# Bilinear field-pair interactions over gathered embeddings, followed by a three-layer network

A Trainium2 kernel in raw Bass, and a series of changes to it. Each change is traced through the code, then its result is given.

The kernel walks 256 tiles in 128 groups of two, and `plan` builds one list `steps` that the tensor, scalar, vector and gpsimd blocks all follow in the same order. The sync block streams 32 slices of the pair kernel through three `k_raw` slots; scalar rounds each into `k_hi`, and vector (below `POOL_FROM`) or gpsimd writes the remainder into `k_lo`, in rings of eight. Embeddings are gathered or picked by one-hot matmuls, stored as high and low parts in `x_split`, and multiplied on the tensor engine into `t_ps`. Vector multiplies each group by `partner` into the `prod` ring, and `reduce` sums those products into `sum_ps`, which scalar saves per window before the final layers reuse the ring buffers. Explicit semaphores carry every ordering between engines.

## The inputs

The reference program's inputs, by name, type and shape:

~~~text
dense_ctx: float32 [512, 16]
ids: int32 [512, 32]
tbl_0: float32 [1250, 64]
tbl_1: float32 [1250, 64]
tbl_2: float32 [12500, 64]
tbl_3: float32 [1250, 64]
tbl_4: float32 [12500, 64]
tbl_5: float32 [1250, 64]
tbl_6: float32 [12500, 64]
tbl_7: float32 [1250, 64]
tbl_8: float32 [1000, 64]
tbl_9: float32 [12500, 64]
tbl_10: float32 [125000, 64]
tbl_11: float32 [1250, 64]
tbl_12: float32 [1250, 64]
tbl_13: float32 [12500, 64]
tbl_14: float32 [12500, 64]
tbl_15: float32 [125000, 64]
tbl_16: float32 [1250, 64]
tbl_17: float32 [1000, 64]
tbl_18: float32 [1250, 64]
tbl_19: float32 [125000, 64]
tbl_20: float32 [1250, 64]
tbl_21: float32 [1000, 64]
tbl_22: float32 [1250, 64]
tbl_23: float32 [12500, 64]
tbl_24: float32 [1250, 64]
tbl_25: float32 [1250, 64]
tbl_26: float32 [1250, 64]
tbl_27: float32 [1250, 64]
tbl_28: float32 [1250, 64]
tbl_29: float32 [1250, 64]
tbl_30: float32 [1250, 64]
tbl_31: float32 [1250, 64]
W_top1: float32 [272, 512]
b_top1: float32 [512]
W_top2: float32 [512, 256]
b_top2: float32 [256]
W_top3: float32 [256, 1]
L0_rec_kernel: float32 [64, 496, 64]
L0_rec_W: float32 [256, 496]
L0_rec_b: float32 [256]
~~~

## The kernel

This version passes the check below.

~~~python
from contextlib import ExitStack
import concourse.bass as bass
from concourse import mybir
F32 = mybir.dt.float32
F32R = mybir.dt.float32r
U32 = mybir.dt.uint32
I32 = mybir.dt.int32
ALU = mybir.AluOpType
ACT = mybir.ActivationFunctionType
P = 128
BATCH = 512
FIELDS = 32
EMB = 64
D1 = 256
CTX = 16
H1, H2 = 512, 256
BT = BATCH // P
CHUNKS = FIELDS // 2
CHUNK_ORDER = list(range(CHUNKS))
FIELD = [2 * k + f for k in CHUNK_ORDER for f in range(2)]
ONE_HOT = (0, )
FIELDS_FIRST = [0, 1]
V_ROWS = 125
SPLITS_FIRST = 1
OH_RING = 4
TILES = [(c, i) for c in range(CHUNKS) for i in range(2 * c + 1)]
NT = len(TILES)
GROUPS = NT // 2
COLS = 4
SLOTS = 16
WIN = COLS * SLOTS
WINS = NT // WIN
KS = 8
SLICES = NT // KS
K_RAW = 3
K_RING = 8
POOL_FROM = 10
EARLY = 3
VECTOR_LEAD = 24
POOL_LEAD = 40
T_RING = 3
LEAD = 4
E_RING = 3
G_RING = 4
LATE = SLICES - 8
CTX_ROWS = 96
PROD_RING = 4
def pair_index(i, j):
    return i * FIELDS - i * (i + 1) // 2 + (j - i - 1)
GATHERED = [c for c in range(CHUNKS) if c not in ONE_HOT]
FIELDS_ORDER = FIELDS_FIRST + [c for c in range(CHUNKS) if c not in FIELDS_FIRST]
def last_group(c):
    return ((c + 1) ** 2 - 1) // 2
def plan():
    steps, slices, chunks = [], 0, 0
    for g in range(GROUPS):
        room = (2 * g - KS) // KS + K_RING
        while chunks < CHUNKS and (chunks < len(FIELDS_FIRST) or
                                   chunks * chunks - min(LEAD, max(0, 2 * chunks - 2)) <= 2 * g + 1):
            early = EARLY * (chunks - 1) // 2 if chunks >= len(FIELDS_FIRST) else SPLITS_FIRST if chunks else 0
            while slices < min(POOL_FROM, room, early):
                steps.append(("split", slices))
                slices += 1
            c = FIELDS_ORDER[chunks]
            steps.append(("one_hot" if c in ONE_HOT else "fields", c))
            chunks += 1
        while slices < SLICES and KS * slices <= 2 * g + 1 + KS:
            steps.append(("split", slices))
            slices += 1
        steps.append(("group", g))
        lead = VECTOR_LEAD if slices < POOL_FROM else POOL_LEAD
        if g % 4 == 3 and slices < min(SLICES, room, (2 * g + lead) // KS):
            steps.append(("split", slices))
            slices += 1
    return steps
def build(nc, ids, ids_t, iota, pick, tables, kern, w_pairs, b_int, ctx_rows, w_ctx_rows, w1, b1, w2, b2, w3, ident, selector, out):
    steps = plan()
    with ExitStack() as ctx:
        def sb(name, shape, dt=F32):
            return ctx.enter_context(nc.sbuf_tensor(name, shape, dt))
        def sem(name):
            return ctx.enter_context(nc.semaphore(name))
        ids_sb = sb("ids_sb", [P, BT, FIELDS], U32)
        gathered = sb("gathered", [P, G_RING, BT, 2 * EMB])
        table_raw = sb("table_raw", [V_ROWS, 2, 10 * EMB])
        table_split = sb("table_split", [V_ROWS, 2, 10, 2 * EMB], F32R)
        one_hot = sb("one_hot", [V_ROWS, OH_RING, BATCH], F32R)
        iota_sb = sb("iota_sb", list(iota.shape))
        pick_sb = sb("pick_sb", [P, 3 * EMB], F32R)
        x_split = sb("x_split", [P, FIELDS, BATCH], F32R)
        partner = sb("partner", [P, E_RING, BATCH])
        k_raw = sb("k_raw", [P, K_RAW, KS * P])
        k_hi = sb("k_hi", [P, K_RING, KS, P], F32R)
        k_lo = sb("k_lo", [P, K_RING, KS, P], F32R)
        prod = sb("prod", [P, PROD_RING, 2, BATCH])
        pair_sums = sb("pair_sums", [P, WINS, BATCH])
        ids_raw, ids_f = pair_sums[0:V_ROWS, 0:2].bitcast(I32), pair_sums[0:V_ROWS, 2:4]
        ident_sb = sb("ident_sb", [P, P])
        sel_sb = sb("sel_sb", [P, 2 * 32 - 2])
        w_pairs_raw = k_raw[:, 0, :].rearrange("p (w n) -> p w n", n=D1)
        ctx_split = sb("ctx_split", [CTX_ROWS, BATCH], F32R)
        w_ctx_split = sb("w_ctx_split", [CTX_ROWS, H1], F32R)
        w1_sb = gathered[:, 0:2].rearrange("p r t n -> p (r t n)").rearrange("p (k n) -> p k n", n=H1)
        w2_sb = gathered[:, 2:4].rearrange("p r t n -> p (r t n)").rearrange("p (k n) -> p k n", n=H2)
        w3_sb = sb("w3_sb", [P, H2 // P])
        b_int_sb = sb("b_int_sb", [P, D1 // P])
        b1_sb = sb("b1_sb", [P, H1 // P])
        b2_sb = sb("b2_sb", [P, H2 // P])
        h1_sb = prod[:, 0:2].rearrange("p a b n -> p (a b) n")
        h2_sb, y_sb = prod[:, 2], prod[0:1, 3, 0]
        pick_raw = prod[:, 2, 0, 0:3 * EMB]
        ctx_raw, w_ctx_raw = prod[0:CTX_ROWS, 3, 0], prod[0:CTX_ROWS, 3, 1]
        def late(s, n):
            return [k[:, s % K_RING].rearrange("p k m -> p (k m)").rearrange("p (a n) -> p a n", n=n)
                    for k in (k_hi, k_lo)]
        w1_hi, w1_lo = late(LATE, H1)
        wp_hi, wp_lo = late(LATE + 1, D1)
        sums_hi, sums_lo = zip(*(late(LATE + 2 + k, BATCH) for k in range(2)))
        z_hi, z_lo = late(LATE + 4, BATCH)
        t_ps = ctx.enter_context(nc.psum_tensor("t_ps", [P, T_RING, 2, BATCH], F32))
        tp_ps = ctx.enter_context(nc.psum_tensor("tp_ps", [P, BATCH], F32))
        sum_ps = ctx.enter_context(nc.psum_tensor("sum_ps", [P, BATCH], F32))
        ids_in = sem("ids_in")
        ident_in = sem("ident_in")
        top_in = sem("top_in")
        ctx_in = sem("ctx_in")
        pick_in = sem("pick_in")
        iota_in = sem("iota_in")
        pick_ready = sem("pick_ready")
        ctx_rounded = sem("ctx_rounded")
        ctx_ready = sem("ctx_ready")
        late_rounded = sem("late_rounded")
        late_ready = sem("late_ready")
        last_rounded = sem("last_rounded")
        last_ready = sem("last_ready")
        z_rounded = sem("z_rounded")
        late_in = sem("late_in")
        raw_in = [sem(f"raw_in{r}") for r in range(K_RAW)]
        rows_in = [sem(f"rows_in{r}") for r in range(G_RING)]
        k_rounded = sem("k_rounded")
        k_ready_v = sem("k_ready_v")
        k_ready_p = sem("k_ready_p")
        def wait_split(engine, s):
            if s < POOL_FROM:
                engine.wait_ge(k_ready_v, s + 1)
            else:
                engine.wait_ge(k_ready_p, s - POOL_FROM + 1)
        turned = sem("turned")
        table_in = [sem(f"table_in{k}") for k in range(2)]
        table_rounded = sem("table_rounded")
        table_ready = sem("table_ready")
        one_hot_ready = sem("one_hot_ready")
        one_hot_used = sem("one_hot_used")
        rows_picked = sem("rows_picked")
        x_kept = sem("x_kept")
        small, before = [], 0
        for c in [c for c in FIELDS_ORDER if c in ONE_HOT]:
            for f in range(2):
                per = tables[FIELD[2 * c + f]].shape[0] // V_ROWS
                small.append((FIELD[2 * c + f], per, 0 if per == 10 else 10, before))
                before += per
        def small_of(c, f):
            return 2 * [c for c in FIELDS_ORDER if c in ONE_HOT].index(c) + f
        def load_small(engine, k):
            field, per, _, _ = small[k]
            if k >= 2:
                engine.wait_ge(table_ready, k - 1)
            engine.dma_start(table_raw[:, k % 2, 0:per * EMB],
                             tables[field].rearrange("(p r) e -> p (r e)", r=per)).then_inc(table_in[k % 2], 16)
            engine.dma_start(ids_raw[:, k % 2, :], ids_t[field:field + 1, :].broadcast_to([V_ROWS, BATCH])
                             ).then_inc(table_in[k % 2], 16)
        def wait_bank(engine, c):
            k = FIELDS_ORDER.index(c)
            if k >= 1:
                last = FIELDS_ORDER[k - 1]
                if last in ONE_HOT:
                    engine.wait_ge(partner_ready, k)
                else:
                    engine.wait_ge(high_ready, 2 * GATHERED.index(last) + 2)
        def wait_x(engine, c):
            gathered_by = len([a for a in GATHERED if a <= c])
            picked_by = len([a for a in ONE_HOT if a <= c])
            if gathered_by:
                engine.wait_ge(low_ready, 2 * gathered_by)
            if picked_by:
                engine.wait_ge(x_kept, 2 * picked_by)
        high_ready = sem("high_ready")
        low_ready = sem("low_ready")
        partner_ready = sem("partner_ready")
        t_ready = sem("t_ready")
        prod_ready = sem("prod_ready")
        prod_used = sem("prod_used")
        window_kept = sem("window_kept")
        z_done = sem("z_done")
        z_kept = sem("z_kept")
        h1_done = sem("h1_done")
        h1_kept_a = sem("h1_kept_a")
        h1_kept_v = sem("h1_kept_v")
        h2_done = sem("h2_done")
        h2_kept_a = sem("h2_kept_a")
        h2_kept_v = sem("h2_kept_v")
        y_done = sem("y_done")
        y_kept = sem("y_kept")
        stored = sem("stored")
        block = ctx.enter_context(nc.Block())
        TOP = [
               (w3_sb[:], w3), (b_int_sb[:], b_int), (b1_sb[:], b1), (b2_sb[:], b2)]
        n_top = 16 * len(TOP)
        def late_splits():
            yield w1_hi, w1_lo, w1_sb
            yield wp_hi, wp_lo, w_pairs_raw
            yield sums_hi[0], sums_lo[0], pair_sums[:, 0:2]
            yield sums_hi[1][:, 0:1], sums_lo[1][:, 0:1], pair_sums[:, 2:3]
        @block.sync
        def _(sp):
            sp.dma_start(ids_sb[:], ids.bitcast(U32).rearrange("(t p) f -> p t f", p=P)).then_inc(ids_in, 16)
            def load_slice(s):
                if s >= K_RAW:
                    wait_split(sp, s - K_RAW)
                for half in range(2):
                    sp.dma_start(k_raw[half * EMB:(half + 1) * EMB, s % K_RAW, :],
                                 kern[:, s * KS * P:(s + 1) * KS * P]).then_inc(raw_in[s % K_RAW], 16)
            load_small(sp, 0)
            sp.dma_start(iota_sb[:], iota).then_inc(iota_in, 16)
            load_small(sp, 1)
            sp.dma_start(ident_sb[:], ident).then_inc(ident_in, 16)
            sp.dma_start(sel_sb[:], selector).then_inc(ident_in, 16)
            sp.dma_start(ctx_raw, ctx_rows).then_inc(ctx_in, 16)
            sp.dma_start(w_ctx_raw, w_ctx_rows).then_inc(ctx_in, 16)
            sp.dma_start(pick_raw, pick).then_inc(pick_in, 16)
            for s in range(SLICES):
                load_slice(s)
                if s == K_RING:
                    for dst, src in TOP:
                        sp.dma_start(dst, src).then_inc(top_in, 16)
            wait_split(sp, SLICES - 1)
            sp.dma_start(w_pairs_raw, w_pairs).then_inc(late_in, 16)
            sp.wait_ge(turned, len(GATHERED))
            sp.dma_start(w1_sb, w1[0:D1].rearrange("(k p) n -> p k n", p=P)).then_inc(late_in, 16)
            sp.dma_start(w2_sb, w2.rearrange("(k p) n -> p k n", p=P)).then_inc(late_in, 16)
            sp.wait_ge(y_kept, 1)
            sp.dma_start(out.rearrange("b a -> a b"), y_sb).then_inc(stored, 16)
            sp.wait_ge(stored, 16)
        @block.gpsimd
        def _(pool):
            pool.wait_ge(ids_in, 16)
            def gather(n):
                if n >= G_RING:
                    pool.wait_ge(turned, n - G_RING + 1)
                for f in range(2):
                    field = FIELD[2 * GATHERED[n] + f]
                    for t in range(BT):
                        pool.indirect_dma_start(
                            gathered[:, n % G_RING, t, f * EMB:(f + 1) * EMB], None, tables[field],
                            bass.IndirectOffsetOnAxis(ap=ids_sb[:, t, field:field + 1], axis=0),
                        ).then_inc(rows_in[n % G_RING], 16)
            for n in range(G_RING - 1):
                gather(n)
            for kind, n in steps:
                if kind == "fields" and GATHERED.index(n) + G_RING - 1 < len(GATHERED):
                    gather(GATHERED.index(n) + G_RING - 1)
                if kind == "split" and n >= POOL_FROM:
                    pool.wait_ge(k_rounded, n + 1)
                    hi = k_hi[:, n % K_RING].rearrange("p k m -> p (k m)")
                    lo = k_lo[:, n % K_RING].rearrange("p k m -> p (k m)")
                    pool.tensor_tensor(lo, k_raw[:, n % K_RAW, :], hi.bitcast(F32), ALU.subtract).then_inc(k_ready_p, 1)
            for n, (hi, lo, whole) in enumerate(late_splits()):
                pool.wait_ge(late_rounded, n + 1)
                pool.tensor_tensor(lo, whole, hi.bitcast(F32), ALU.subtract).then_inc(late_ready, 1)
        @block.tensor
        def _(pe):
            def turn(c):
                n = GATHERED.index(c)
                if n == 0:
                    pe.wait_ge(ident_in, 32)
                pe.wait_ge(rows_in[n % G_RING], 2 * BT * 16 * (n // G_RING + 1))
                wait_bank(pe, c)
                for t in range(BT):
                    mm = pe.transpose(tp_ps[:, t * P:(t + 1) * P], gathered[:, n % G_RING, t], ident_sb[:])
                mm.then_inc(turned, 1)
            def pick_rows(c):
                wait_bank(pe, c)
                for f in range(2):
                    k = small_of(c, f)
                    _, per, _, first = small[k]
                    pe.wait_ge(table_ready, k + 1)
                    if f == 1:
                        pe.wait_ge(x_kept, k)
                    for r in range(per):
                        pe.wait_ge(one_hot_ready, first + r + 1)
                        pe.matmul(tp_ps[:], table_split[:, k % 2, r, :], one_hot[:, (first + r) % OH_RING, :],
                                  start=(r == 0), stop=(r == per - 1)).then_inc(one_hot_used, 1)
                pe.wait_ge(x_kept, k + 1)
                if k == 1:
                    pe.wait_ge(pick_ready, 1)
                pe.matmul(tp_ps[:], pick_sb[:, EMB:3 * EMB], x_split[:, 2 * c, :], start=True, stop=False)
                pe.matmul(tp_ps[:], pick_sb[:, 0:2 * EMB], x_split[:, 2 * c + 1, :], start=False,
                          stop=True).then_inc(rows_picked, 1)
            def products(g):
                if g >= T_RING:
                    pe.wait_ge(prod_ready, g - T_RING + 1)
                for h in range(2):
                    t = 2 * g + h
                    c, i = TILES[t]
                    s, k = t // KS, t % KS
                    if t % KS == 0:
                        wait_split(pe, s)
                    if i == 0 or (i == 1 and h == 0):
                        wait_x(pe, c)
                    pe.matmul(t_ps[:, g % T_RING, h, :], k_hi[:, s % K_RING, k, :], x_split[:, i, :], start=True, stop=False)
                    mm = pe.matmul(t_ps[:, g % T_RING, h, :], k_lo[:, s % K_RING, k, :], x_split[:, i, :],
                                   start=False, stop=True)
                mm.then_inc(t_ready, 1)
            def reduce(q):
                w, k = q // SLOTS, q % SLOTS
                pe.wait_ge(prod_ready, 2 * q + 2)
                if k == 0 and w >= 1:
                    pe.wait_ge(window_kept, w)
                for j in range(COLS):
                    t = COLS * q + j
                    mm = pe.matmul(sum_ps[32 * j:32 * j + 32, :], sel_sb[:, 30 - 2 * k:62 - 2 * k],
                                   prod[:, (t // 2) % PROD_RING, t % 2, :], start=(k == 0), stop=(k == SLOTS - 1),
                                   tile_position=(0, 32 * j))
                mm.then_inc(prod_used, 1)
            for kind, n in steps:
                if kind == "fields":
                    turn(n)
                if kind == "one_hot":
                    pick_rows(n)
                if kind == "group":
                    products(n)
                    if n % 2 == 1 and n >= 3:
                        reduce((n - 3) // 2)
            def three(out, w_hi, w_lo, x_hi, x_lo, start, stop):
                pe.matmul(out, w_hi, x_hi, start=start, stop=False)
                pe.matmul(out, w_hi, x_lo, start=False, stop=False)
                return pe.matmul(out, w_lo, x_hi, start=False, stop=stop)
            z_ps = t_ps[:, (GROUPS - 3) % T_RING]
            def z_windows(windows):
                for m in range(D1 // P):
                    for w in windows:
                        cols = slice(m * P, (m + 1) * P)
                        mm = three(z_ps[:, m, :], wp_hi[:, w, cols], wp_lo[:, w, cols], sums_hi[w // 2][:, w % 2, :],
                                   sums_lo[w // 2][:, w % 2, :], start=(w == 0), stop=(w == WINS - 1))
                    if w == WINS - 1:
                        mm.then_inc(z_done, 1)
            pe.wait_ge(late_ready, 4)
            pe.wait_ge(prod_ready, GROUPS - 2)
            z_windows(range(WINS - 1))
            reduce(GROUPS // 2 - 1)
            h1_ps = [t_ps[:, g % T_RING, h, :] for g in (GROUPS - 2, GROUPS - 1) for h in range(2)]
            pe.wait_ge(ctx_ready, 2)
            for n in range(H1 // P):
                pe.matmul(h1_ps[n], w_ctx_split[:, n * P:(n + 1) * P], ctx_split[:], start=True, stop=False)
            pe.wait_ge(last_ready, 1)
            z_windows([WINS - 1])
            for n, m in [(0, 0), (1, 0), (0, 1), (1, 1), (2, 0), (2, 1), (3, 0), (3, 1)]:
                if n == 0:
                    pe.wait_ge(z_kept, m + 1)
                cols = slice(n * P, (n + 1) * P)
                mm = three(h1_ps[n], w1_hi[:, m, cols], w1_lo[:, m, cols], z_hi[:, m, :], z_lo[:, m, :],
                           start=False, stop=(m == 1))
                if m == 1:
                    mm.then_inc(h1_done, 1)
            h2_ps = [tp_ps[:], sum_ps[:]]
            for m in range(H1 // P):
                pe.wait_ge(h1_kept_a if m % 2 == 0 else h1_kept_v, m // 2 + 1)
                for n in range(H2 // P):
                    mm = pe.matmul(h2_ps[n], w2_sb[:, m, n * P:(n + 1) * P], h1_sb[:, m, :],
                                   start=(m == 0), stop=(m == H1 // P - 1))
                    if m == H1 // P - 1:
                        mm.then_inc(h2_done, 1)
            for m in range(H2 // P):
                pe.wait_ge(h2_kept_a if m == 0 else h2_kept_v, 1)
                mm = pe.matmul(z_ps[0:1, 0, :], w3_sb[:, m:m + 1], h2_sb[:, m, :], start=(m == 0),
                               stop=(m == H2 // P - 1))
            mm.then_inc(y_done, 1)
        @block.scalar
        def _(act):
            def keep_window(w):
                act.wait_ge(prod_used, SLOTS * (w + 1))
                act.copy(pair_sums[:, w, :], sum_ps[:]).then_inc(window_kept, 1)
            def round_small(k):
                _, per, _, _ = small[k]
                act.wait_ge(table_in[k % 2], 32 * (k // 2 + 1))
                act.copy(ids_f[:, k % 2, :], ids_raw[:, k % 2, :])
                act.copy(table_split[:, k % 2, 0:per, 0:EMB],
                         table_raw[:, k % 2, 0:per * EMB].rearrange("p (r e) -> p r e", e=EMB)
                         ).then_inc(table_rounded, 1)
            for k in range(min(2, len(small))):
                round_small(k)
            if len(small) > 2:
                load_small(act, 2)
            act.wait_ge(pick_in, 16)
            act.copy(pick_sb[:], pick_raw).then_inc(pick_ready, 1)
            act.wait_ge(ctx_in, 32)
            act.copy(ctx_split[:], ctx_raw).then_inc(ctx_rounded, 1)
            act.copy(w_ctx_split[:], w_ctx_raw).then_inc(ctx_rounded, 1)
            for kind, n in steps:
                if kind == "split":
                    act.wait_ge(raw_in[n % K_RAW], 32 * (n // K_RAW + 1))
                    if n >= K_RING:
                        act.wait_ge(t_ready, (n - K_RING + 1) * KS // 2)
                    act.copy(k_hi[:, n % K_RING].rearrange("p k m -> p (k m)"), k_raw[:, n % K_RAW, :]).then_inc(k_rounded, 1)
                if kind == "one_hot":
                    for f in range(2):
                        k = small_of(n, f)
                        act.wait_ge(one_hot_used, small[k][3] + small[k][1])
                        act.copy(x_split[:, 2 * n + f, :], tp_ps[:]).then_inc(x_kept, 1)
                        if k + 2 < len(small):
                            round_small(k + 2)
                            if k + 3 < len(small) and k + 3 >= 3:
                                load_small(act, k + 3)
                    act.wait_ge(rows_picked, small_of(n, 1) // 2 + 1)
                if kind == "fields":
                    act.wait_ge(turned, GATHERED.index(n) + 1)
                if kind in ("fields", "one_hot"):
                    if n >= E_RING:
                        act.wait_ge(prod_ready, last_group(n - E_RING) + 1)
                    act.copy(partner[:, n % E_RING, :], tp_ps[:]).then_inc(partner_ready, 1)
                if kind == "fields":
                    for f in range(2):
                        rows = slice(f * EMB, (f + 1) * EMB)
                        act.copy(x_split[rows, 2 * n + f, :], tp_ps[rows, :]).then_inc(high_ready, 1)
                if kind == "group" and n % 2 == 1 and n >= 3 and (n - 3) // 2 % SLOTS == SLOTS - 1 and n < GROUPS - 1:
                    keep_window((n - 3) // 2 // SLOTS)
                if kind == "group" and n == LATE * KS // 2 + 20:
                    act.wait_ge(late_in, 48)
                    act.wait_ge(top_in, n_top)
                    act.wait_ge(t_ready, (LATE + 5) * KS // 2)
                    for hi, _, whole in late_splits():
                        act.copy(hi, whole).then_inc(late_rounded, 1)
            act.wait_ge(prod_used, SLOTS * WINS)
            act.copy(sums_hi[1][:, 1, :], sum_ps[:]).then_inc(last_rounded, 1)
            for m in range(2):
                act.wait_ge(z_done, m + 1)
                act.activation(z_hi[:, m, :], t_ps[:, (GROUPS - 3) % T_RING, m, :], ACT.Identity,
                               bias=b_int_sb[:, m:m + 1]).then_inc(z_rounded, 1)
            for m in (0, 2):
                act.wait_ge(h1_done, m + 1)
                act.activation(h1_sb[:, m, :], t_ps[:, (GROUPS - 2 + m // 2) % T_RING, m % 2, :], ACT.Relu,
                               bias=b1_sb[:, m:m + 1]).then_inc(h1_kept_a, 1)
            act.wait_ge(h2_done, 1)
            act.activation(h2_sb[:, 0, :], tp_ps[:], ACT.Relu, bias=b2_sb[:, 0:1]).then_inc(h2_kept_a, 1)
            act.wait_ge(y_done, 1)
            act.copy(y_sb, t_ps[0:1, (GROUPS - 3) % T_RING, 0, :]).then_inc(y_kept, 1)
        @block.vector
        def _(dve):
            dve.wait_ge(iota_in, 16)
            for kind, n in steps:
                if kind == "split" and n < POOL_FROM:
                    dve.wait_ge(k_rounded, n + 1)
                    hi = k_hi[:, n % K_RING].rearrange("p k m -> p (k m)")
                    lo = k_lo[:, n % K_RING].rearrange("p k m -> p (k m)")
                    dve.tensor_tensor(lo, k_raw[:, n % K_RAW, :], hi.bitcast(F32), ALU.subtract).then_inc(k_ready_v, 1)
                if kind == "one_hot":
                    for f in range(2):
                        k = small_of(n, f)
                        _, per, column, first = small[k]
                        dve.wait_ge(table_rounded, k + 1)
                        dve.tensor_tensor(table_split[:, k % 2, 0:per, EMB:],
                                          table_raw[:, k % 2, 0:per * EMB].rearrange("p (r e) -> p r e", e=EMB),
                                          table_split[:, k % 2, 0:per, 0:EMB].bitcast(F32),
                                          ALU.subtract).then_inc(table_ready, 1)
                        for r in range(per):
                            if first + r >= OH_RING:
                                dve.wait_ge(one_hot_used, first + r - OH_RING + 1)
                            dve.tensor_scalar(one_hot[:, (first + r) % OH_RING, :], ids_f[:, k % 2, :],
                                              iota_sb[:, column + r:column + r + 1], None,
                                              ALU.is_equal).then_inc(one_hot_ready, 1)
                if kind == "fields":
                    for f in range(2):
                        dve.wait_ge(high_ready, 2 * GATHERED.index(n) + f + 1)
                        rows, other = slice(f * EMB, (f + 1) * EMB), slice((1 - f) * EMB, (2 - f) * EMB)
                        dve.tensor_tensor(x_split[other, 2 * n + f, :], partner[rows, n % E_RING, :],
                                          x_split[rows, 2 * n + f, :].bitcast(F32), ALU.subtract).then_inc(low_ready, 1)
                if kind == "group":
                    if n == 0:
                        for k, (parts, raw, row) in enumerate([(ctx_split, ctx_raw, 32), (w_ctx_split, w_ctx_raw, 64)]):
                            dve.wait_ge(ctx_rounded, k + 1)
                            low = parts[row:row + CTX, :]
                            dve.tensor_tensor(low, raw[row:row + CTX, :], low.bitcast(F32), ALU.subtract).then_inc(ctx_ready, 1)
                    c0, c1 = TILES[2 * n][0], TILES[2 * n + 1][0]
                    dve.wait_ge(t_ready, n + 1)
                    if n >= PROD_RING:
                        dve.wait_ge(prod_used, (n - PROD_RING) // 2 + 1)
                    dve.wait_ge(partner_ready, FIELDS_ORDER.index(c1) + 1)
                    a, b = c0 % E_RING, c1 % E_RING
                    q = partner[:, a:a + 1, :].broadcast_to([P, 2, BATCH])
                    if b == a + 1:
                        q = partner[:, a:b + 1, :]
                    if b < a:
                        q = partner[:, ::-(E_RING - 1), :]
                    dve.tensor_tensor(prod[:, n % PROD_RING], t_ps[:, n % T_RING], q, ALU.mult).then_inc(prod_ready, 1)
            dve.wait_ge(last_rounded, 1)
            dve.tensor_tensor(sums_lo[1][:, 1, :], sum_ps[:], sums_hi[1][:, 1, :].bitcast(F32),
                              ALU.subtract).then_inc(last_ready, 1)
            dve.wait_ge(top_in, n_top)
            for m in range(2):
                dve.wait_ge(z_rounded, m + 1)
                dve.scalar_tensor_tensor(out=z_lo[:, m, :], in0=t_ps[:, (GROUPS - 3) % T_RING, m, :],
                                         scalar=b_int_sb[:, m:m + 1], in1=z_hi[:, m, :].bitcast(F32), op0=ALU.add,
                                         op1=ALU.subtract).then_inc(z_kept, 1)
            for m in (1, 3):
                dve.wait_ge(h1_done, m + 1)
                dve.tensor_scalar(h1_sb[:, m, :], t_ps[:, (GROUPS - 2 + m // 2) % T_RING, m % 2, :], b1_sb[:, m:m + 1],
                                  0.0, ALU.add, ALU.max).then_inc(h1_kept_v, 1)
            dve.wait_ge(h2_done, 2)
            dve.tensor_scalar(h2_sb[:, 1, :], sum_ps[:], b2_sb[:, 1:2], 0.0, ALU.add, ALU.max).then_inc(h2_kept_v, 1)
def kernel(**inputs):
    import numpy as np
    import concourse.bacc as bacc
    from concourse.bass_utils import run_bass_kernel_spmd
    kern = np.asarray(inputs["L0_rec_kernel"])
    w = np.asarray(inputs["L0_rec_W"])
    kern_tiles = np.zeros((EMB, NT, 2, EMB), kern.dtype)
    w_pairs = np.zeros((P, WINS, D1), w.dtype)
    for t, (c, i) in enumerate(TILES):
        for h in range(2):
            j = 2 * c + h
            if i < j:
                a, b = FIELD[i], FIELD[j]
                pair = pair_index(min(a, b), max(a, b))
                kern_tiles[:, t, h, :] = kern[:, pair, :].T if a < b else kern[:, pair, :]
                q, k = t // COLS, t // COLS % SLOTS
                w_pairs[32 * (t % COLS) + 2 * k + h, q // SLOTS, :] = w[:, pair]
    def three_times(rows):
        out = np.zeros((CTX_ROWS, rows.shape[1]), rows.dtype)
        for k in range(3):
            out[32 * k:32 * k + CTX] = rows
        return out
    selector = np.zeros((P, 62), np.float32)
    selector[0:EMB, 30] = 1
    selector[EMB:P, 31] = 1
    row_numbers = [np.arange(V_ROWS)[:, None] * per + np.arange(per) for per in (10, 8)]
    pick = np.zeros((P, 3 * EMB), np.float32)
    pick[np.arange(P), EMB + np.arange(P) % EMB] = 1
    arrays = {
        "ids_t": np.asarray(inputs["ids"]).T,
        "iota": np.concatenate(row_numbers, axis=1).astype(np.float32),
        "pick": pick,
        "ids": np.asarray(inputs["ids"]),
        **{f"tbl_{f}": np.asarray(inputs[f"tbl_{f}"]) for f in range(FIELDS)},
        "kern": kern_tiles.reshape(EMB, NT * P),
        "w_pairs": w_pairs,
        "b_int": np.asarray(inputs["L0_rec_b"]).reshape(-1, P).T,
        "ctx_rows": three_times(np.asarray(inputs["dense_ctx"]).T),
        "w_ctx_rows": three_times(np.asarray(inputs["W_top1"])[D1:]),
        "w1": np.asarray(inputs["W_top1"]),
        "b1": np.asarray(inputs["b_top1"]).reshape(-1, P).T,
        "w2": np.asarray(inputs["W_top2"]),
        "b2": np.asarray(inputs["b_top2"]).reshape(-1, P).T,
        "w3": np.asarray(inputs["W_top3"]).reshape(-1, P).T,
        "ident": np.eye(P, dtype=np.float32),
        "selector": selector,
    }
    nc = bacc.Bacc("TRN2", target_bir_lowering=False, num_devices=1)
    arrays = {f"in_{name}": np.ascontiguousarray(a) for name, a in arrays.items()}
    aps = {name[3:]: nc.dram_tensor(name, a.shape, mybir.dt.from_np(a.dtype), kind="ExternalInput").ap()
           for name, a in arrays.items()}
    tables = [aps.pop(f"tbl_{f}") for f in range(FIELDS)]
    out = nc.dram_tensor("out_y", (BATCH, 1), F32, kind="ExternalOutput").ap()
    build(nc, tables=tables, out=out, **aps)
    return run_bass_kernel_spmd(nc, [arrays], core_ids=[0]).results[0]["out_y"]
~~~

## The check

Each version is built for the chip and then run in the instruction-level simulator with its race detector on. The run must end, and the outputs must be finite and agree with the reference within bounds. A version can fail by a data race (a PSUM bank conflict among them), a semaphore race, a deadlock, NaN or inf, wrong values, a read of memory that it has not written, or a refusal by the build. The simulator fills memory that was never written with NaN and refuses most reads of bytes that still belong to an earlier tile.

## Change 1, to the kernel above

~~~diff
--- before.py
+++ after.py
@@ -34,10 +34,11 @@
 SLICES = NT // KS
 K_RAW = 3
 K_RING = 8
-POOL_FROM = 10
+POOL_FROM = 12
 EARLY = 3
 VECTOR_LEAD = 24
 POOL_LEAD = 40
+REDUCE_LAG = 2
 T_RING = 3
 LEAD = 4
 E_RING = 3
@@ -57,7 +58,7 @@
         room = (2 * g - KS) // KS + K_RING
         while chunks < CHUNKS and (chunks < len(FIELDS_FIRST) or
                                    chunks * chunks - min(LEAD, max(0, 2 * chunks - 2)) <= 2 * g + 1):
-            early = EARLY * (chunks - 1) // 2 if chunks >= len(FIELDS_FIRST) else SPLITS_FIRST if chunks else 0
+            early = 3 * (chunks - 1) if chunks >= len(FIELDS_FIRST) else SPLITS_FIRST if chunks else 0
             while slices < min(POOL_FROM, room, early):
                 steps.append(("split", slices))
                 slices += 1
@@ -68,8 +69,7 @@
             steps.append(("split", slices))
             slices += 1
         steps.append(("group", g))
-        lead = VECTOR_LEAD if slices < POOL_FROM else POOL_LEAD
-        if g % 4 == 3 and slices < min(SLICES, room, (2 * g + lead) // KS):
+        if g % 4 == 3 and slices < min(SLICES, room, max(POOL_FROM, (2 * g + POOL_LEAD) // KS)):
             steps.append(("split", slices))
             slices += 1
     return steps
~~~

The change raises `POOL_FROM` from 10 to 12, enlarges the early split allowance in `plan` to `3 * (chunks - 1)`, and replaces the lead test after each fourth group with `max(POOL_FROM, ...)`. Two things are to be checked: whether each split of a reused `k_hi` slot waits only for `t_ready` counts from groups earlier in `steps`, and whether `wait_split` names the engine that writes each slice's `k_lo`.

In `plan`, `room = (2 * g - KS) // KS + K_RING` equals g // 4 + 7, and both optional placements require `slices` below it. A slice n placed around group g therefore has n ≤ g // 4 + 6. The `scalar` block waits for `t_ready` at `(n - K_RING + 1) * KS // 2`, which is 4(n − 7), at most g − 4. Slices 8 to 11 stand near groups 10, 15, 16 and 22 and ask for 4, 8, 12 and 16. Only groups already passed in `steps` are needed.

`wait_split`, the `vector` test `n < POOL_FROM` and the `gpsimd` test `n >= POOL_FROM` read one constant. Slices 0 to 11 raise `k_ready_v` to 12, and slices 12 to 31 raise `k_ready_p` to 20. The largest request is 31 − 12 + 1 = 20.

One more order matters. At group 116 `scalar` waits for `late_in`, whose loads `sync` starts only after `wait_split(sp, SLICES - 1)`. Slice 12 follows group 35 and one slice follows each fourth group, so slice 31 stands after group 111, ahead of that wait.

Verdict: it passes the check.

Result: the version passed the check.

## Change 2, to the kernel above

~~~diff
--- before.py
+++ after.py
@@ -34,23 +34,28 @@
 SLICES = NT // KS
 K_RAW = 3
 K_RING = 8
-POOL_FROM = 10
-EARLY = 3
-VECTOR_LEAD = 24
+POOL_FROM = 12
+EARLY = 6
+VECTOR_LEAD = 64
 POOL_LEAD = 40
+REDUCE_LAG = 2
 T_RING = 3
 LEAD = 4
 E_RING = 3
 G_RING = 4
 LATE = SLICES - 8
 CTX_ROWS = 96
-PROD_RING = 4
+REDUCE = 8
+PROD_RING = 8
 def pair_index(i, j):
     return i * FIELDS - i * (i + 1) // 2 + (j - i - 1)
 GATHERED = [c for c in range(CHUNKS) if c not in ONE_HOT]
 FIELDS_ORDER = FIELDS_FIRST + [c for c in range(CHUNKS) if c not in FIELDS_FIRST]
 def last_group(c):
     return ((c + 1) ** 2 - 1) // 2
+def reduced_after(g):
+    first = g - REDUCE_LAG - (REDUCE // 2 - 1)
+    return first // (REDUCE // 2) if first >= 0 and first % (REDUCE // 2) == 0 else None
 def plan():
     steps, slices, chunks = [], 0, 0
     for g in range(GROUPS):
@@ -83,11 +88,12 @@
         ids_sb = sb("ids_sb", [P, BT, FIELDS], U32)
         gathered = sb("gathered", [P, G_RING, BT, 2 * EMB])
         table_raw = sb("table_raw", [V_ROWS, 2, 10 * EMB])
-        table_split = sb("table_split", [V_ROWS, 2, 10, 2 * EMB], F32R)
-        one_hot = sb("one_hot", [V_ROWS, OH_RING, BATCH], F32R)
         iota_sb = sb("iota_sb", list(iota.shape))
         pick_sb = sb("pick_sb", [P, 3 * EMB], F32R)
         x_split = sb("x_split", [P, FIELDS, BATCH], F32R)
+        table_split = x_split[0:V_ROWS, FIELDS - OH_RING - 5:FIELDS - OH_RING].rearrange(
+            "p f b -> p (f b)").rearrange("p (k r e) -> p k r e", k=2, e=2 * EMB)
+        one_hot = x_split[0:V_ROWS, FIELDS - OH_RING:FIELDS]
         partner = sb("partner", [P, E_RING, BATCH])
         k_raw = sb("k_raw", [P, K_RAW, KS * P])
         k_hi = sb("k_hi", [P, K_RING, KS, P], F32R)
@@ -108,8 +114,8 @@
         b2_sb = sb("b2_sb", [P, H2 // P])
         h1_sb = prod[:, 0:2].rearrange("p a b n -> p (a b) n")
         h2_sb, y_sb = prod[:, 2], prod[0:1, 3, 0]
-        pick_raw = prod[:, 2, 0, 0:3 * EMB]
-        ctx_raw, w_ctx_raw = prod[0:CTX_ROWS, 3, 0], prod[0:CTX_ROWS, 3, 1]
+        pick_raw = prod[:, PROD_RING - 2, 0, 0:3 * EMB]
+        ctx_raw, w_ctx_raw = [prod[0:CTX_ROWS, PROD_RING - 1, k] for k in range(2)]
         def late(s, n):
             return [k[:, s % K_RING].rearrange("p k m -> p (k m)").rearrange("p (a n) -> p a n", n=n)
                     for k in (k_hi, k_lo)]
@@ -312,12 +318,12 @@
                                    start=False, stop=True)
                 mm.then_inc(t_ready, 1)
             def reduce(q):
-                w, k = q // SLOTS, q % SLOTS
-                pe.wait_ge(prod_ready, 2 * q + 2)
-                if k == 0 and w >= 1:
+                w = q * REDUCE // WIN
+                pe.wait_ge(prod_ready, (q + 1) * REDUCE // 2)
+                if q * REDUCE % WIN == 0 and w >= 1:
                     pe.wait_ge(window_kept, w)
-                for j in range(COLS):
-                    t = COLS * q + j
+                for t in range(q * REDUCE, (q + 1) * REDUCE):
+                    j, k = t % COLS, t // COLS % SLOTS
                     mm = pe.matmul(sum_ps[32 * j:32 * j + 32, :], sel_sb[:, 30 - 2 * k:62 - 2 * k],
                                    prod[:, (t // 2) % PROD_RING, t % 2, :], start=(k == 0), stop=(k == SLOTS - 1),
                                    tile_position=(0, 32 * j))
@@ -329,8 +335,8 @@
                     pick_rows(n)
                 if kind == "group":
                     products(n)
-                    if n % 2 == 1 and n >= 3:
-                        reduce((n - 3) // 2)
+                    if reduced_after(n) is not None:
+                        reduce(reduced_after(n))
             def three(out, w_hi, w_lo, x_hi, x_lo, start, stop):
                 pe.matmul(out, w_hi, x_hi, start=start, stop=False)
                 pe.matmul(out, w_hi, x_lo, start=False, stop=False)
@@ -347,7 +353,7 @@
             pe.wait_ge(late_ready, 4)
             pe.wait_ge(prod_ready, GROUPS - 2)
             z_windows(range(WINS - 1))
-            reduce(GROUPS // 2 - 1)
+            reduce(NT // REDUCE - 1)
             h1_ps = [t_ps[:, g % T_RING, h, :] for g in (GROUPS - 2, GROUPS - 1) for h in range(2)]
             pe.wait_ge(ctx_ready, 2)
             for n in range(H1 // P):
@@ -378,7 +384,7 @@
         @block.scalar
         def _(act):
             def keep_window(w):
-                act.wait_ge(prod_used, SLOTS * (w + 1))
+                act.wait_ge(prod_used, WIN // REDUCE * (w + 1))
                 act.copy(pair_sums[:, w, :], sum_ps[:]).then_inc(window_kept, 1)
             def round_small(k):
                 _, per, _, _ = small[k]
@@ -422,15 +428,15 @@
                     for f in range(2):
                         rows = slice(f * EMB, (f + 1) * EMB)
                         act.copy(x_split[rows, 2 * n + f, :], tp_ps[rows, :]).then_inc(high_ready, 1)
-                if kind == "group" and n % 2 == 1 and n >= 3 and (n - 3) // 2 % SLOTS == SLOTS - 1 and n < GROUPS - 1:
-                    keep_window((n - 3) // 2 // SLOTS)
+                if kind == "group" and reduced_after(n) is not None and (reduced_after(n) + 1) * REDUCE % WIN == 0:
+                    keep_window(reduced_after(n) * REDUCE // WIN)
                 if kind == "group" and n == LATE * KS // 2 + 20:
                     act.wait_ge(late_in, 48)
                     act.wait_ge(top_in, n_top)
                     act.wait_ge(t_ready, (LATE + 5) * KS // 2)
                     for hi, _, whole in late_splits():
                         act.copy(hi, whole).then_inc(late_rounded, 1)
-            act.wait_ge(prod_used, SLOTS * WINS)
+            act.wait_ge(prod_used, NT // REDUCE)
             act.copy(sums_hi[1][:, 1, :], sum_ps[:]).then_inc(last_rounded, 1)
             for m in range(2):
                 act.wait_ge(z_done, m + 1)
@@ -483,7 +489,7 @@
                     c0, c1 = TILES[2 * n][0], TILES[2 * n + 1][0]
                     dve.wait_ge(t_ready, n + 1)
                     if n >= PROD_RING:
-                        dve.wait_ge(prod_used, (n - PROD_RING) // 2 + 1)
+                        dve.wait_ge(prod_used, (n - PROD_RING) // (REDUCE // 2) + 1)
                     dve.wait_ge(partner_ready, FIELDS_ORDER.index(c1) + 1)
                     a, b = c0 % E_RING, c1 % E_RING
                     q = partner[:, a:a + 1, :].broadcast_to([P, 2, BATCH])
~~~

The change reduces eight tiles per `reduce` call, doubles `PROD_RING`, lays `table_split` and `one_hot` inside `x_split`, and schedules splits earlier. Two things are to be checked: whether every `prod_used` wait matches the increments that the new `reduce` has made by then, and whether all use of `table_split` and `one_hot` ends before fields 23 to 31 of `x_split` are written.

`reduced_after(g)` yields calls 0 to 30 after groups 5, 9, …, 125, and `reduce(NT // REDUCE - 1)` is call 31, so `prod_used` ends at 32, the final `scalar` threshold. `keep_window(w)` asks for 8(w + 1) at calls 7, 15 and 23. In `vector`, group n overwrites slot n % 8, last read by call (n − 8) // 4, and waits for that number plus one. That call follows a group no later than n − 3 and needs products only through its own four groups. The counts match.

`table_split` and `one_hot` occupy fields 23 to 27 and 28 to 31. Each matmul reading them raises `one_hot_used`, and `scalar` waits for the full count before copying the second picked field. The same engine writes field 23 only at chunk 11, and `vector` follows through `high_ready`. The reads have ended.

The sharing frees 18,432 bytes per partition while `prod` grows by 16,384. The schedule puts slice 31 after group 111, before `scalar` waits at group 116 for `late_in`, whose loads need that slice split.

Verdict: it passes the check.

Result: the version passed the check.

## Change 3, to the kernel above

~~~diff
--- before.py
+++ after.py
@@ -34,7 +34,7 @@
 SLICES = NT // KS
 K_RAW = 3
 K_RING = 8
-POOL_FROM = 10
+POOL_FROM = 16
 EARLY = 3
 VECTOR_LEAD = 24
 POOL_LEAD = 40
@@ -83,11 +83,12 @@
         ids_sb = sb("ids_sb", [P, BT, FIELDS], U32)
         gathered = sb("gathered", [P, G_RING, BT, 2 * EMB])
         table_raw = sb("table_raw", [V_ROWS, 2, 10 * EMB])
-        table_split = sb("table_split", [V_ROWS, 2, 10, 2 * EMB], F32R)
-        one_hot = sb("one_hot", [V_ROWS, OH_RING, BATCH], F32R)
         iota_sb = sb("iota_sb", list(iota.shape))
         pick_sb = sb("pick_sb", [P, 3 * EMB], F32R)
         x_split = sb("x_split", [P, FIELDS, BATCH], F32R)
+        table_split = x_split[0:V_ROWS, FIELDS - OH_RING - 5:FIELDS - OH_RING].rearrange(
+            "p f b -> p (f b)").rearrange("p (k r e) -> p k r e", k=2, e=2 * EMB)
+        one_hot = x_split[0:V_ROWS, FIELDS - OH_RING:FIELDS]
         partner = sb("partner", [P, E_RING, BATCH])
         k_raw = sb("k_raw", [P, K_RAW, KS * P])
         k_hi = sb("k_hi", [P, K_RING, KS, P], F32R)
@@ -108,8 +109,8 @@
         b2_sb = sb("b2_sb", [P, H2 // P])
         h1_sb = prod[:, 0:2].rearrange("p a b n -> p (a b) n")
         h2_sb, y_sb = prod[:, 2], prod[0:1, 3, 0]
-        pick_raw = prod[:, 2, 0, 0:3 * EMB]
-        ctx_raw, w_ctx_raw = prod[0:CTX_ROWS, 3, 0], prod[0:CTX_ROWS, 3, 1]
+        pick_raw = prod[:, PROD_RING - 2, 0, 0:3 * EMB]
+        ctx_raw, w_ctx_raw = [prod[0:CTX_ROWS, PROD_RING - 1, k] for k in range(2)]
         def late(s, n):
             return [k[:, s % K_RING].rearrange("p k m -> p (k m)").rearrange("p (a n) -> p a n", n=n)
                     for k in (k_hi, k_lo)]
~~~

The change moves slices 10 to 15 from the `gpsimd` block to the `vector` block, places `table_split` and `one_hot` in the last nine fields of `x_split`, and rewrites the `prod` staging indices through `PROD_RING`. Two things are to be checked: whether the last reads of `table_split` and `one_hot` are ordered before `x_split` reuses their bytes, and whether vector splits past `K_RING` wait only on earlier groups.

`table_split` now lies in fields 23 to 27 of `x_split` and `one_hot` in fields 28 to 31. Every matmul reading them raises `one_hot_used`. `scalar` waits for the whole count in its `one_hot` step and writes field 23 only at chunk 11, with `vector` behind `high_ready`. This place holds.

`room` is g // 4 + 7, so a slice n past `K_RING` asks for `t_ready` of 4(n − 7), at most g − 4. This place holds too.

The pace of `plan` decides. Ten slices exist at group 31, still below `POOL_FROM`, so the lead is 24 and (62 + 24) // 8 = 10 admits none. From group 35 on, k + 3 slices exist after group 4k + 3: slice 30 follows group 115 and slice 31 follows group 119. At group 116 `scalar` stops at `act.wait_ge(late_in, 48)`. `sync` issues those loads only after `wait_split(sp, SLICES - 1)`, which needs `k_ready_p` at 16. `gpsimd` supplies the sixteenth only after `k_rounded` reaches 32, and that increment stands behind `scalar`'s wait. The tensor block then stops at group 124, the first to read slice 31.

Verdict: it deadlocks.

Result: the version deadlocked.

~~~text
DeadlockException: Deadlock detected!
simulate(): machine quiescent with 45 timeline(s) still parked — deadlock:
  core 0 I-161: parked on SemWait { wait: SyncWait { sync_type: semaphore, id: 124, ant_name: Some("k_ready_p"), wait_mode: sem_ge_imm, wait_value: Some(16), wait_reg: None }, receive_overhead_ns: 0 }
  core 0 I-1727: parked on DeviceAcquire { device: Engine { engine: PE, component: WAIT_STAGE }, role: OTHER, parts: DeviceParts { mask: 65535, mode: 0 } }
  core 0 I-1727: parked on SemWait { wait: SyncWait { sync_type: semaphore, id: 124, ant_name: Some("k_ready_p"), wait_mode: sem_ge_imm, wait_value: Some(16), wait_reg: None }, receive_overhead_ns: 29 }
  core 0 I-1728: parked on DeviceAcquire { device: Engine { engine: PE, component: WAIT_STAGE }, role: OTHER, parts: DeviceParts { mask: 65535, mode: 0 } }
[cut]
~~~

## Change 4, on top of change 1

~~~diff
--- before.py
+++ after.py
@@ -45,13 +45,17 @@
 G_RING = 4
 LATE = SLICES - 8
 CTX_ROWS = 96
-PROD_RING = 4
+REDUCE = 8
+PROD_RING = 8
 def pair_index(i, j):
     return i * FIELDS - i * (i + 1) // 2 + (j - i - 1)
 GATHERED = [c for c in range(CHUNKS) if c not in ONE_HOT]
 FIELDS_ORDER = FIELDS_FIRST + [c for c in range(CHUNKS) if c not in FIELDS_FIRST]
 def last_group(c):
     return ((c + 1) ** 2 - 1) // 2
+def reduced_after(g):
+    first = g - REDUCE_LAG - (REDUCE // 2 - 1)
+    return first // (REDUCE // 2) if first >= 0 and first % (REDUCE // 2) == 0 else None
 def plan():
     steps, slices, chunks = [], 0, 0
     for g in range(GROUPS):
@@ -312,12 +316,12 @@
                                    start=False, stop=True)
                 mm.then_inc(t_ready, 1)
             def reduce(q):
-                w, k = q // SLOTS, q % SLOTS
-                pe.wait_ge(prod_ready, 2 * q + 2)
-                if k == 0 and w >= 1:
+                w = q * REDUCE // WIN
+                pe.wait_ge(prod_ready, (q + 1) * REDUCE // 2)
+                if q * REDUCE % WIN == 0 and w >= 1:
                     pe.wait_ge(window_kept, w)
-                for j in range(COLS):
-                    t = COLS * q + j
+                for t in range(q * REDUCE, (q + 1) * REDUCE):
+                    j, k = t % COLS, t // COLS % SLOTS
                     mm = pe.matmul(sum_ps[32 * j:32 * j + 32, :], sel_sb[:, 30 - 2 * k:62 - 2 * k],
                                    prod[:, (t // 2) % PROD_RING, t % 2, :], start=(k == 0), stop=(k == SLOTS - 1),
                                    tile_position=(0, 32 * j))
@@ -329,8 +333,8 @@
                     pick_rows(n)
                 if kind == "group":
                     products(n)
-                    if n % 2 == 1 and n >= 3:
-                        reduce((n - 3) // 2)
+                    if reduced_after(n) is not None:
+                        reduce(reduced_after(n))
             def three(out, w_hi, w_lo, x_hi, x_lo, start, stop):
                 pe.matmul(out, w_hi, x_hi, start=start, stop=False)
                 pe.matmul(out, w_hi, x_lo, start=False, stop=False)
~~~

The change makes each `reduce` call cover eight tiles, issues it where `reduced_after` says, and doubles `PROD_RING` to 8. Two things are to be checked: whether every `prod_used` threshold in the `scalar` and `vector` blocks is reached by the increments `reduce` has made by that point, and whether the larger `prod` fits in SBUF beside the other buffers.

Each `reduce` call raises `prod_used` once per eight tiles, but the waits keep their old arithmetic. `keep_window(0)` asks for 16 at group 33, where eight calls exist. In `vector`, group 14 asks for (14 − 8) // 2 + 1 = 4, while call 3 follows group 17, whose `products` needs `prod_ready` at 15, that is, group 14 itself. These waits could never be met, but only a running program reaches them.

The buffers allocated before `prod` take, per partition: `ids_sb` 512 bytes, `gathered` 8,192, `table_raw` 5,120, `table_split` 10,240, `one_hot` 8,192, `iota_sb` 72, `pick_sb` 768, `x_split` 65,536, `partner` 6,144, `k_raw` 12,288, and `k_hi` with `k_lo` 65,536. That is 182,600 bytes. The Trainium skill's page "SBUF — State Buffer" gives 224 KiB less 16 KiB of descriptor scratch, 212,992 bytes, so less than 30 KiB remains.

`[P, PROD_RING, 2, BATCH]` with eight slots needs 8 · 2 · 512 · 4 bytes, 32 KiB. The allocation `prod = sb(...)` runs before `nc.Block()` and any engine code, so the build stops there, ahead of the semaphore fault.

Verdict: the build refuses it.

Result: the version was refused by the build.

~~~text
AssertionError: ran out of SBUF while allocating tensor prod (dt.float32[128, 8, 2, 512]); need 32768B, have 30208B (base=199136, top=229344)
  line 567, in kernel: build(nc, tables=tables, out=out, **aps)
  line 99, in build: prod = sb("prod", [P, PROD_RING, 2, BATCH])
  line 84, in sb: return ctx.enter_context(nc.sbuf_tensor(name, shape, dt))
~~~

## Change 5, to the kernel above

~~~diff
--- before.py
+++ after.py
@@ -34,9 +34,9 @@
 SLICES = NT // KS
 K_RAW = 3
 K_RING = 8
-POOL_FROM = 10
-EARLY = 3
-VECTOR_LEAD = 24
+POOL_FROM = 12
+EARLY = 6
+VECTOR_LEAD = 64
 POOL_LEAD = 40
 T_RING = 3
 LEAD = 4
@@ -57,7 +57,7 @@
         room = (2 * g - KS) // KS + K_RING
         while chunks < CHUNKS and (chunks < len(FIELDS_FIRST) or
                                    chunks * chunks - min(LEAD, max(0, 2 * chunks - 2)) <= 2 * g + 1):
-            early = EARLY * (chunks - 1) // 2 if chunks >= len(FIELDS_FIRST) else SPLITS_FIRST if chunks else 0
+            early = 3 * (chunks - 1) if chunks >= len(FIELDS_FIRST) else SPLITS_FIRST if chunks else 0
             while slices < min(POOL_FROM, room, early):
                 steps.append(("split", slices))
                 slices += 1
~~~

The change raises `POOL_FROM` to 12 and `VECTOR_LEAD` to 64, and lets `plan` place up to `3 * (chunks - 1)` splits before a chunk. Two things are to be checked: whether `room` keeps every split in `steps` behind the groups whose `t_ready` frees its `k_hi` slot, and whether `load_slice` refills a `k_raw` slot only after the engine owning that slice has finished reading it.

`room` is g // 4 + 7 and caps the early loop. After a fourth group, `VECTOR_LEAD` gives (2g + 64) // 8, which is g // 4 + 8, so `room` binds there too. A slice n placed around group g has n ≤ g // 4 + 6, and the `scalar` wait on `t_ready` of 4(n − 7) is at most g − 4. Slice 8 stands before group 10 and asks for 4; slice 11 stands before group 22 and asks for 16. The slots are freed by earlier groups.

`load_slice(s)` refills slot s % 3 after `wait_split(sp, s - K_RAW)`, and that slot last held slice s − 3. Its readers are the `scalar` copy and the subtraction; the subtraction waits for `k_rounded`, so its own increment covers both. Slice 14 waits for `k_ready_v` at 12 and slice 15 for `k_ready_p` at 1, the engines that the tests on `POOL_FROM` select.

`sync` also holds the `late_in` loads for slice 31, and `scalar` waits for them at group 116. Slice 12 follows group 35 and one follows each fourth group, so slice 31 follows group 111, in time.

Verdict: it passes the check.

Result: the version passed the check.

## Change 6, on top of change 1

~~~diff
--- before.py
+++ after.py
@@ -38,7 +38,6 @@
 EARLY = 3
 VECTOR_LEAD = 24
 POOL_LEAD = 40
-REDUCE_LAG = 2
 T_RING = 3
 LEAD = 4
 E_RING = 3
@@ -69,7 +68,8 @@
             steps.append(("split", slices))
             slices += 1
         steps.append(("group", g))
-        if g % 4 == 3 and slices < min(SLICES, room, max(POOL_FROM, (2 * g + POOL_LEAD) // KS)):
+        lead = VECTOR_LEAD if slices < POOL_FROM else POOL_LEAD
+        if g % 4 == 3 and slices < min(SLICES, room, (2 * g + lead) // KS):
             steps.append(("split", slices))
             slices += 1
     return steps
~~~

The change deletes `REDUCE_LAG` and restores the `lead` test with `VECTOR_LEAD` and `POOL_LEAD` after each fourth group, keeping the early allowance of `3 * (chunks - 1)`. Two things are to be checked: whether `plan` still issues each slice before the first group that reads it, and whether each early split's `t_ready` wait can be met by groups that precede it in `steps`.

Slice s is first read by tile 8s, in group 4s. Before appending group g, `plan` runs `while slices < SLICES and KS * slices <= 2 * g + 1 + KS`, so 8 · `slices` exceeds 2g + 9 or all 32 slices are listed, and every slice the group reads is already listed. The restored `VECTOR_LEAD` test adds nothing early: at group 3 it allows (6 + 24) // 8 = 3 against six slices present. The early loop brings the count to 3, 6, 8, 9, 11 and 12 before groups 1, 2, 6, 10, 16 and 22. The first place holds.

Those placements stay below `room`, g // 4 + 7. Slice 8 before group 10 asks for `t_ready` of 4, slices 9 and 10 before group 16 ask for 8 and 12, and slice 11 before group 22 asks for 16. Each count belongs to groups already listed.

`POOL_LEAD` then admits slice 12 after group 35 and one slice after each fourth group, so slice 31 follows group 111. `scalar` rounds it before waiting at group 116 for `late_in`, whose loads need that slice. `REDUCE_LAG` had no reader.

Verdict: it passes the check.

Result: the version passed the check.

## Change 7, on top of change 2

~~~diff
--- before.py
+++ after.py
@@ -35,8 +35,8 @@
 K_RAW = 3
 K_RING = 8
 POOL_FROM = 12
-EARLY = 6
-VECTOR_LEAD = 64
+EARLY = 3
+VECTOR_LEAD = 24
 POOL_LEAD = 40
 REDUCE_LAG = 2
 T_RING = 3
@@ -436,7 +436,7 @@
                     act.wait_ge(t_ready, (LATE + 5) * KS // 2)
                     for hi, _, whole in late_splits():
                         act.copy(hi, whole).then_inc(late_rounded, 1)
-            act.wait_ge(prod_used, NT // REDUCE)
+            act.wait_ge(prod_used, SLOTS * WINS)
             act.copy(sums_hi[1][:, 1, :], sum_ps[:]).then_inc(last_rounded, 1)
             for m in range(2):
                 act.wait_ge(z_done, m + 1)
@@ -489,7 +489,7 @@
                     c0, c1 = TILES[2 * n][0], TILES[2 * n + 1][0]
                     dve.wait_ge(t_ready, n + 1)
                     if n >= PROD_RING:
-                        dve.wait_ge(prod_used, (n - PROD_RING) // (REDUCE // 2) + 1)
+                        dve.wait_ge(prod_used, (n - PROD_RING) // 2 + 1)
                     dve.wait_ge(partner_ready, FIELDS_ORDER.index(c1) + 1)
                     a, b = c0 % E_RING, c1 % E_RING
                     q = partner[:, a:a + 1, :].broadcast_to([P, 2, BATCH])
~~~

The change sets `EARLY` to 3 and `VECTOR_LEAD` to 24, and writes two `prod_used` waits with `SLOTS * WINS` and `(n - PROD_RING) // 2 + 1`. Two things are to be checked: whether the final `scalar` wait equals a count that all `reduce` calls together reach, and whether the `vector` wait before each `prod` write needs only `reduce` calls able to run before that group.

`reduced_after` issues calls 0 to 30 and the tail issues call 31, each raising `prod_used` once, so the total is 32. The final `scalar` wait asks for `SLOTS * WINS`, which is 64, and cannot be met. It stands behind all 128 groups, however, and the second place stops the engines much earlier.

In `vector`, group n waits for (n − 8) // 2 + 1, while one call covers four groups. Groups 12 and 13 ask for 3; call 2 follows group 13 and needs `prod_ready` at 12, so they proceed. Group 14 asks for 4, that is, call 3. `reduced_after(17)` is 3, so this call comes after `products(17)`.

`products(17)` first waits for `prod_ready` at 17 − 3 + 1 = 15, which needs the product of group 14. Thus `vector` holds group 14 for `prod_used` at 4, the tensor block holds group 17 for `prod_ready` at 15, and call 3 stands behind group 17. Neither count can rise. Chunk 7's turn stands before group 22, so `scalar` and `gpsimd` also stop, waiting for `turned` at 7.

Verdict: it deadlocks.

Result: the version deadlocked.

~~~text
DeadlockException: Deadlock detected!
simulate(): machine quiescent with 40 timeline(s) still parked — deadlock:
  core 0 I-1878: parked on SemWait { wait: SyncWait { sync_type: semaphore, id: 125, ant_name: Some("turned"), wait_mode: sem_ge_imm, wait_value: Some(7), wait_reg: None }, receive_overhead_ns: 4 }
  core 0 I-2147: parked on SemWait { wait: SyncWait { sync_type: semaphore, id: 139, ant_name: Some("prod_used"), wait_mode: sem_ge_imm, wait_value: Some(4), wait_reg: None }, receive_overhead_ns: 11 }
  core 0 I-419: parked on SemWait { wait: SyncWait { sync_type: semaphore, id: 125, ant_name: Some("turned"), wait_mode: sem_ge_imm, wait_value: Some(7), wait_reg: None }, receive_overhead_ns: 8 }
[cut]
~~~
